# A change to a kernel

A Trainium2 kernel in Tile for eight cores. Each change is traced through the code before it is run; then its result is given, and at the end why.

## The reference

~~~python
import numpy as np
import jax
import jax.numpy as jnp
def _softmax(x, axis=-1):
    return jax.nn.softmax(x, axis=axis)
def _gelu(x):
    return jax.nn.gelu(x, approximate=True)
def _silu(x):
    return jax.nn.silu(x)
def _sigmoid(x):
    return jax.nn.sigmoid(x)
def _layernorm(x, axis=-1, eps=1e-05):
    m = jnp.mean(x, axis=axis, keepdims=True)
    v = jnp.var(x, axis=axis, keepdims=True)
    return (x - m) / jnp.sqrt(v + eps)
def _scatter_add(tgt, idx, src, axis=0):
    return tgt.at[idx].add(src)
def _segment_sum(src, seg, n):
    return jax.ops.segment_sum(src, seg, n)
kernel_name = 'mk_macaron_d1_jaxref_r4_3e321f'
def setup_float32(seed: int=0):
    np.random.seed(seed)
    _w = jnp.asarray
    def _L0_attn_setup():
        import jax, jax.numpy as jnp
        import numpy as np
        D_MODEL = 256
        N_HEADS = 16
        K_TOP = 64
        D_HEAD = D_MODEL // N_HEADS
        key = jax.random.key(0)
        ks = jax.random.split(key, 9)
        B, L = (8, 1024)
        bound = 1.0 / np.sqrt(D_MODEL)
        lin = lambda k: jax.random.uniform(k, (D_MODEL, D_MODEL), jnp.float32, -bound, bound)
        vec = lambda k: jax.random.uniform(k, (D_MODEL,), jnp.float32, -bound, bound)
        return {'query': jax.random.normal(ks[0], (B, L, D_MODEL), jnp.float32), 'Wq': lin(ks[1]), 'bq': vec(ks[2]), 'Wk': lin(ks[3]), 'bk': vec(ks[4]), 'Wv': lin(ks[5]), 'bv': vec(ks[6]), 'Wo': lin(ks[7]), 'bo': vec(ks[8])}
    _L0_attn_in = _L0_attn_setup()
    def _L0_ffn_setup():
        import jax, jax.numpy as jnp
        import numpy as np
        B, S, H, E = (2, 2048, 256, 8)
        SCALE = 0.5
        key = jax.random.key(0)
        k1, k2 = jax.random.split(key)
        x = jax.random.normal(k1, (B, S, H), dtype=jnp.float32)
        gate_w = jax.random.normal(k2, (E, H), dtype=jnp.float32) * 0.02
        coeff = SCALE * (1.0 + 0.05 * jnp.arange(E, dtype=jnp.float32))
        expert_w = coeff[:, None, None] * jnp.eye(H, dtype=jnp.float32)
        return {'x': x, 'gate_w': gate_w, 'expert_w': expert_w}
    _L0_ffn_in = _L0_ffn_setup()
    _d = {'L0_attn_query': _L0_attn_in['query'], 'L0_attn_Wq': _L0_attn_in['Wq'], 'L0_attn_bq': _L0_attn_in['bq'], 'L0_attn_Wk': _L0_attn_in['Wk'], 'L0_attn_bk': _L0_attn_in['bk'], 'L0_attn_Wv': _L0_attn_in['Wv'], 'L0_attn_bv': _L0_attn_in['bv'], 'L0_attn_Wo': _L0_attn_in['Wo'], 'L0_attn_bo': _L0_attn_in['bo'], 'L0_ffn_gate_w': _L0_ffn_in['gate_w'], 'L0_ffn_expert_w': _L0_ffn_in['expert_w']}
    _x0 = _d['L0_attn_query']
    _d['L0_attn_query'] = jax.random.normal(jax.random.fold_in(jax.random.key(0), 1), (16, 1024, 256), dtype=_x0.dtype)
    del _x0
    return _d
def reference_float32(L0_attn_query, L0_attn_Wq, L0_attn_bq, L0_attn_Wk, L0_attn_bk, L0_attn_Wv, L0_attn_bv, L0_attn_Wo, L0_attn_bo, L0_ffn_gate_w, L0_ffn_expert_w):
    def _L0_attn_ref(query, Wq, bq, Wk, bk, Wv, bv, Wo, bo):
        import jax, jax.numpy as jnp
        import numpy as np
        D_MODEL = 256
        N_HEADS = 16
        K_TOP = 64
        D_HEAD = D_MODEL // N_HEADS
        B, L_q, D = query.shape
        L_k = L_q
        F_q = L_q // 2 + 1
        F_k = L_k // 2 + 1
        k_top = min(K_TOP, F_q)
        def proj(x, W, b):
            return (x @ W + b).reshape(B, -1, N_HEADS, D_HEAD).transpose(0, 2, 1, 3)
        q = proj(query, Wq, bq)
        k = proj(query, Wk, bk)
        v = proj(query, Wv, bv)
        q_freq = jnp.fft.rfft(q, axis=2)
        k_freq = jnp.fft.rfft(k, axis=2)
        v_freq = jnp.fft.rfft(v, axis=2)
        q_energy = jnp.abs(q_freq).mean(axis=-1)
        _, idx = jax.lax.top_k(q_energy, k_top)
        mapped_idx = jnp.clip(jnp.round(idx.astype(jnp.float32) * (F_k - 1) / (F_q - 1)).astype(jnp.int32), 0, F_k - 1)
        gather = lambda x, i: jnp.take_along_axis(x, i[..., None], axis=2)
        q_top = gather(q_freq, idx)
        k_top_freq = gather(k_freq, mapped_idx)
        v_top = gather(v_freq, mapped_idx)
        eps = 1e-08
        attn_score = (q_top.real * k_top_freq.real).sum(-1) / (D_HEAD ** 0.5 + eps)
        attn = jax.nn.softmax(attn_score, axis=-1)[..., None]
        q_mean_freq = q_freq.mean(axis=2, keepdims=True)
        out_freq = jnp.broadcast_to(q_mean_freq, (B, N_HEADS, F_q, D_HEAD))
        src = (attn * v_top.real).astype(out_freq.dtype)
        bi = jnp.arange(B)[:, None, None]
        hi = jnp.arange(N_HEADS)[None, :, None]
        out_freq = out_freq.at[bi, hi, idx].set(src)
        out_time = jnp.fft.irfft(out_freq, n=L_q, axis=2)
        out = out_time.transpose(0, 2, 1, 3).reshape(B, L_q, D)
        return out @ Wo + bo
    def _L0_ffn_ref(x, gate_w, expert_w):
        import jax, jax.numpy as jnp
        import numpy as np
        B, S, H, E = (2, 2048, 256, 8)
        SCALE = 0.5
        scores = jnp.einsum('bsh,eh->bse', x, gate_w)
        chosen = jnp.argmax(scores, axis=-1)
        onehot = jax.nn.one_hot(chosen, gate_w.shape[0], dtype=x.dtype)
        expert_out = jnp.einsum('bsh,efh->bsef', x, expert_w)
        return x + jnp.einsum('bsef,bse->bsf', expert_out, onehot)
    x = L0_attn_query
    x = x + 0.5 * _L0_ffn_ref(_layernorm(x, axis=-1), L0_ffn_gate_w, L0_ffn_expert_w)
    x = x + _L0_attn_ref(_layernorm(x, axis=-1), L0_attn_Wq, L0_attn_bq, L0_attn_Wk, L0_attn_bk, L0_attn_Wv, L0_attn_bv, L0_attn_Wo, L0_attn_bo)
    x = x + 0.5 * _L0_ffn_ref(_layernorm(x, axis=-1), L0_ffn_gate_w, L0_ffn_expert_w)
    return x
_drawn_inputs = setup_float32
def setup_float32(seed=0):
    import zlib
    import numpy as np
    out = dict(_drawn_inputs(seed))
    spreads = {}
    factors = {'L0_attn_Wq': 5.775,
     'L0_attn_bq': 7.62,
     'L0_attn_Wk': 8.0,
     'L0_attn_bk': 8.0,
     'L0_attn_Wv': 8.0,
     'L0_attn_bv': 7.388,
     'L0_attn_Wo': 4.629,
     'L0_attn_bo': 2.874}
    for name, (base, spread) in spreads.items():
        noise = np.random.default_rng([zlib.crc32(name.encode()), seed]).standard_normal(out[name].shape)
        drawn = base * np.exp(spread * noise) if base else spread * noise
        out[name] = jnp.asarray(drawn.astype(out[name].dtype))
    for name, factor in factors.items():
        out[name] = (out[name] * factor).astype(out[name].dtype)
    return out
def setup_inputs():
    return {k: jnp.asarray(v).astype(jnp.bfloat16) for k, v in setup_float32(0).items()}
def reference(**inputs):
    out = reference_float32(**{k: v.astype(jnp.float32) for k, v in inputs.items()})
    return jax.tree.map(lambda v: v.astype(jnp.bfloat16), out)
~~~

## The kernel

This version passes the check below. Parts that the changes do not touch are left out, as marked.

~~~python
import numpy as np
import concourse.bass as bass
import concourse.tile as tile
from concourse import mybir
from concourse.libnrt import (
    PhysicalAddress,
    get_dma_mask_from_physical,
    logical_to_physical_core_id,
)
F32 = mybir.dt.float32
F16 = mybir.dt.float16
BF16 = mybir.dt.bfloat16
ALU = mybir.AluOpType
ACTF = mybir.ActivationFunctionType
AX = mybir.AxisListType
P = 128
L = 1024
D = 256
E = 8
NS = 8
NF = 258
TOPK = 64
QS = 1.0 / 256.0
BIG = 1.0e30
LO_IDX = [0, 1, 4, 5, 8, 9, 12, 13, 16]
def input_shard_spec():
    return {"L0_attn_query": (("core_a", "core_b", "hbm"), None, None)}
def _tokens():
    p = np.arange(P)
    tok = np.zeros((NS, P), np.int64)
    for j in range(4):
        tok[j] = 4 * p + j
        tok[4 + j] = 512 + 4 * p + j
    return tok
def _constants():
    tok = _tokens()
# ... lines 37 to 66 left out
    iv = np.zeros((P, 8, 4 * P))
# ... lines 68 to 80 left out
    iv = np.concatenate([iv.reshape(P, -1), ivx.reshape(P, -1)], axis=1)
    fwl = fw[:, LO_IDX] - fw[:, LO_IDX].astype(np.float16).astype(np.float64)
    gs = np.zeros((P, 2, 2, 64))
    ex = np.zeros((P, 2, 2, P))
    for m in range(2):
        for par in range(2):
            for c in range(P):
                r = par * 32 + 8 * m + c // 16
                gs[c, m, par, r] = 1.0
                ex[r, m, par, c] = 1.0
    ident = np.eye(P)
    flip = ident[::-1]
    flip0 = np.zeros((P, P))
    for p in range(P):
        flip0[(P - p) % P, p] = 1.0
    small = np.concatenate([ident, flip, flip0, gs.reshape(P, -1), ex.reshape(P, -1)], axis=1)
    fwc = np.concatenate([fw.reshape(P, -1), fwl.reshape(P, -1)], axis=1)
    sw = np.zeros((64, 132))
    for r in range(32):
        sw[32 + r, 128 + r // 8] = 1.0
    for r in range(64):
        sw[r, (r + 32) % 64] = 1.0
        sw[r, 64 + r] = 1.0
        sw[r, 64 + (r + 32) % 64] = 1.0
    rs = np.zeros((32, E + 4 * P))
    for r in range(32):
        rs[r, r % E] = 1.0
        rs[r, E + (r // E) * P:E + (r // E + 1) * P] = 1.0
    return rs.astype(np.float16), fwc.astype(np.float16), small.astype(np.float16), iv.astype(np.float16), sw.astype(np.float32)
def kernel(tc: tile.TileContext, ins: dict, outs: list) -> None:
    nc = tc.nc
    x = ins["L0_attn_query"]
    out = outs[0]
    rs_np, fw_np, small_np, iv_np, sw_np = _constants()
    fw_d = nc.inline_tensor(fw_np, name="c_fw")
    rs_d = nc.inline_tensor(rs_np, name="c_rs")
    small_d = nc.inline_tensor(small_np, name="c_small")
    iv_d = nc.inline_tensor(iv_np, name="c_iv")
    sw_d = nc.inline_tensor(sw_np, name="c_sw")
    NSM = small_np.shape[1]
    from contextlib import ExitStack
    with ExitStack() as es:
        ec = es.enter_context
        cp = ec(tc.tile_pool(name="consts", bufs=1))
        dp = ec(tc.tile_pool(name="dram", bufs=2, space=bass.MemoryType.DRAM))
        wk = ec(tc.tile_pool(name="work", bufs=2))
        w1 = ec(tc.tile_pool(name="work1", bufs=1))
        sm = ec(tc.tile_pool(name="small", bufs=3))
        pT = ec(tc.tile_pool(name="pT", bufs=1, space=bass.MemoryType.PSUM))
        pF = ec(tc.tile_pool(name="pF", bufs=2, space=bass.MemoryType.PSUM))
        pA = ec(tc.tile_pool(name="pA", bufs=2, space=bass.MemoryType.PSUM))
        pS = ec(tc.tile_pool(name="pS", bufs=1, space=bass.MemoryType.PSUM))
        small = cp.tile([P, NSM], F16, name="smallc")
        C0 = 3 * P
        C1 = C0 + 256 + 512
        C2 = 17 * NF
        fwt = w1.tile([P, 26 * NF], F16, tag="fwb", name="fwt")
        ident = small[:, 0:P]
        flip = small[:, P:2 * P]
        flip0 = small[:, 2 * P:C0]
        gs = small[:, C0:C0 + 256].rearrange("p (m q r) -> p m q r", m=2, q=2)
        ex = small[:, C0 + 256:C1].rearrange("p (m q r) -> p m q r", m=2, q=2)
        fw = fwt[:, 0:C2].rearrange("p (a f) -> p a f", f=NF)
        fwl = fwt[:, C2:26 * NF].rearrange("p (a f) -> p a f", f=NF)
        xin, xraw = [], []
        for b in range(2):
            xin.append(wk.tile([P, NS, D], BF16, tag="xa", bufs=4, name=f"xin{b}"))
            xraw.append(cp.tile([P, 4, D], BF16, name=f"xraw{b}"))
        def load_x(b):
            nc.sync.dma_start(out=xin[b][:, 0:4, :], in_=x[b, 0:512, :].rearrange("(p i) c -> p i c", i=4))
            nc.scalar.dma_start(out=xraw[b][:], in_=x[b, 512:1024, :].rearrange("(p i) c -> p i c", i=4))
        gw = cp.tile([E, D], BF16, name="gw")
        nc.sync.dma_start(out=gw[:], in_=ins["L0_ffn_gate_w"][:, :])
        nc.scalar.dma_start(out=small[:, 0:C0], in_=small_d[:, 0:C0])
        load_x(0)
        rsel = cp.tile([32, E + 4 * P], F16, name="rsel")
        nc.sync.dma_start(out=rsel[:], in_=rs_d[:, :])
        wld = w1.tile([P, E, 2, D], BF16, tag="xn", name="wld")
        sw = cp.tile([64, 132], F32, name="sw")
        nc.sync.dma_start(out=sw[:], in_=sw_d[:, :])
        for q in range(2):
            nc.sync.dma_start(out=wld[:, q * 4:q * 4 + 4], in_=ins["L0_ffn_expert_w"][q * 4:q * 4 + 4, :, :].rearrange("e (t p) h -> p e t h", p=P))
        load_x(1)
        wq = {}
        for nm in ("q", "k", "v", "o"):
            wq[nm] = cp.tile([P, 2, D], BF16, name=f"w{nm}")
        brow = cp.tile([P, 4, D], BF16, name="brow")
        ivt = w1.tile([P, 34 * P], F16, tag="ivb", name="iv")
        iv = ivt[:, 0:32 * P].rearrange("p (c n) -> p c n", c=8)
        ivx = ivt[:, 32 * P:34 * P].rearrange("p (c n) -> p c n", c=2)
        nc.gpsimd.memset(brow[:], 0.0)
        def late_loads(md):
            nc.sync.dma_start(out=fwt[:, 0:C2], in_=fw_d[:, 0:C2])
            nc.sync.dma_start(out=fwt[:, C2:26 * NF], in_=fw_d[:, C2:26 * NF])
            for nm in ("q", "k", "v", "o"):
                nc.sync.dma_start(out=wq[nm][:], in_=ins[f"L0_attn_W{nm}"][:, :].rearrange("(k p) c -> p k c", p=P))
            for i, nm in enumerate(("q", "k", "v", "o")):
                nc.sync.dma_start(out=brow[0:1, i, :], in_=ins[f"L0_attn_b{nm}"][:].rearrange("(a c) -> a c", a=1))
            nc.sync.dma_start(out=small[:, C0:C1], in_=small_d[:, C0:C1])
            nc.sync.dma_start(out=ivt[:], in_=iv_d[:, :])
        epst = cp.tile([P, 4], F32, name="epst")
        nc.gpsimd.memset(epst[:], -0.5)
        ewt = cp.tile([P, E], F32, name="ewt")
        for e in range(E):
            nc.gpsimd.memset(ewt[:, e:e + 1], float(E - e))
        sel = cp.tile([P, 72], BF16, name="sel")
        nc.gpsimd.memset(sel[:], 0.0)
        nc.gpsimd.memset(sel[:, 39:71].rearrange("p (s e) -> p s e", e=E)[:, :, 0:1], 1.0)
        ohTs = []
        for i in range(4):
            t = cp.tile([P, P], F16, name=f"ohT{i}")
            nc.gpsimd.memset(t[64:P, :], 0.0)
            ohTs.append(t)
        sblk = cp.tile([P, 4, D], F16, name="sblk")
        nc.gpsimd.memset(sblk[64:P], 0.0)
        bpat = cp.tile([P, 2, 2], BF16, name="bpat")
        nc.gpsimd.memset(bpat[:], 0.0)
        nc.gpsimd.memset(bpat[0:1, 0, 0:1], 1024.0)
        bm = cp.tile([P, 2], F16, name="bm")
        nc.gpsimd.memset(bm[:], 0.0)
        nc.gpsimd.memset(bm[0:1, 0:1], 1024.0 / 513.0)
        opat = cp.tile([P, P], BF16, name="opat")
        nc.gpsimd.memset(opat[:], 0.0)
        nc.gpsimd.memset(opat[0:1, 0:1], 1024.0)
        identb = cp.tile([P, P], BF16, name="identb")
        nc.vector.tensor_copy(identb[:], ident)
        gmean = cp.tile([E, 1], F32, name="gmean")
        nc.vector.tensor_reduce(gmean[:], gw[:], axis=AX.X, op=ALU.add)
        nc.vector.tensor_scalar_mul(gmean[:], gmean[:], -1.0 / D)
        gc = w1.tile([E, D], F32, tag="en", bufs=2, name="gc")
        nc.vector.tensor_scalar(gc[:], gw[:], gmean[:], None, ALU.add)
        gh = w1.tile([E, 2, D], BF16, tag="sc", bufs=2, name="gh")
        nc.vector.tensor_copy(gh[:, 0, :], gc[:])
        nc.vector.tensor_tensor(gh[:, 1, :], gc[:], gh[:, 0, :], ALU.subtract)
        G1 = E + 1
        gt = cp.tile([P, 2, 2, G1], BF16, name="gt")
        nc.gpsimd.memset(gt[:, :, 0, E:G1], 1.0 / D)
        nc.gpsimd.memset(gt[:, :, 1, E:G1], 0.0)
        ptg = pT.tile([P, 2, 2, E], BF16, tag="pt")
# ... lines 220 to 223 left out
        wt = cp.tile([P, 2, E, D], BF16, name="wt")
        def prep_w():
            for e2 in range(E // 2):
                pt = pA.tile([P, 2, 2, 512], BF16, tag="pa")
# ... lines 228 to 238 left out
        def prep_w2():
            pws = pS.tile([64, D], F32, tag="ps")
            for e in range(E):
                for k in range(2):
                    nc.tensor.matmul(pws[:], lhsT=sel[:, 7 - e:71 - e], rhs=wt[:, k, e, :],
                                     start=(e == 0 and k == 0), stop=(e == E - 1 and k == 1))
            for s in range(4):
                nc.vector.tensor_scalar(sblk[0:64, s, :], pws[:], sw[:, 128 + s:129 + s], -1.0, ALU.mult, ALU.mult)
        def stats(src, hh):
            sl = slice(hh * 4, hh * 4 + 4)
            st = sm.tile([P, 4, 6], F32, tag="bnst", bufs=6)
            mv = sm.tile([P, 4, 2], F32, tag="bnmv", bufs=6)
            for s in range(4):
                nc.vector.bn_stats(st[:, s, :], src[:, hh * 4 + s, :])
                nc.vector.bn_aggr(mv[:, s, :], st[:, s, :])
            rs = sm.tile([P, 4], F32, tag="rs", bufs=6)
            nc.gpsimd.tensor_scalar(rs[:], mv[:, :, 1], 1e-5, None, ALU.add)
            nc.gpsimd.tensor_tensor(rs[:], rs[:], epst[:], ALU.pow)
            return mv, rs
        PAIR = [0, 1, 2, 3, 4, 7, 6, 5]
        nffn = [0]
        def ffn_prep(src, idt, tdt, base, fast=0):
            xT = wk.tile([P, 2, NS * P], tdt, tag="xT")
            groups, mds = [], []
            for hh in range(2):
                pt = pT.tile([P, 2, 4 * P], tdt, tag="pt")
                for k in range(2):
                    for s in range(4):
                        nc.tensor.transpose(pt[:, k, s * P:(s + 1) * P], src[:, hh * 4 + s, k * P:(k + 1) * P], idt)
                nc.scalar.copy(xT[:, :, hh * 512:(hh + 1) * 512], pt[:])
                ps = pT.tile([P, 4, G1], F32, tag="pt")
                for s in range(4):
                    o = (hh * 4 + s) * P
                    for k in range(2):
                        for v in range(2):
                            nc.tensor.matmul(ps[:, s, :], lhsT=xT[:, k, o:o + P], rhs=gt[:, k, v, :],
                                             start=(k == 0 and v == 0), stop=(k == 1 and v == 1))
                mx = sm.tile([P, 4, 1], F32, tag="mx")
                oh = sm.tile([P, 4, E], F32, tag="oh")
                oh16 = sm.tile([P, 2, 4, E], F16, tag="oh16")
                nc.vector.tensor_reduce(mx[:], ps[:, :, 0:E], axis=AX.X, op=ALU.max)
                nc.vector.tensor_tensor(oh[:], ps[:, :, 0:E], mx[:].broadcast_to([P, 4, E]), ALU.is_ge)
                nc.vector.tensor_tensor(oh[:], oh[:], ewt[:].unsqueeze(1).broadcast_to([P, 4, E]), ALU.mult)
                nc.vector.tensor_reduce(mx[:], oh[:], axis=AX.X, op=ALU.max)
                nc.vector.tensor_tensor(oh16[:, 0], oh[:], mx[:].broadcast_to([P, 4, E]), ALU.is_equal)
                nc.vector.tensor_tensor(oh16[:, 1], oh16[:, 0], ps[:, :, E:G1].broadcast_to([P, 4, E]), ALU.mult)
                po = pT.tile([8 * E, P], F16, tag="pt")
                nc.tensor.transpose(po[:], oh16[:].rearrange("p v s e -> p (v s e)"), ident)
                ohT = ohTs[nffn[0] % 4]
                nffn[0] += 1
                nc.vector.tensor_copy(ohT[0:64, :], po[:])
                mk = wk.tile([P, 4, E, P], F16, tag="mk", bufs=3)
                if hh < fast:
                    bd = w1.tile([32, E, P], F16, tag="bd")
                    nc.vector.tensor_tensor(bd[:], ohT[0:32, :].unsqueeze(1).broadcast_to([32, E, P]),
                                            rsel[:, 0:E].unsqueeze(2).broadcast_to([32, E, P]), ALU.mult)
                    for s in range(4):
                        pm = pA.tile([P, 2, 512], F32, tag="pa")
                        for h in range(2):
                            nc.tensor.matmul(pm[:, h, :], lhsT=rsel[:, E + s * P:E + (s + 1) * P],
                                             rhs=bd[:, h * 4:h * 4 + 4, :], start=True, stop=True)
                        nc.scalar.copy(mk[:, s], pm[:].rearrange("p h (e n) -> p (h e) n", n=P))
                else:
                    md = dp.tile([4 * E, P], F16, tag="md", bufs=4)
                    mds.append(md)
                    nc.sync.dma_start(out=md[:], in_=ohT[0:4 * E, :])
                    nc.sync.dma_start(out=mk[:].rearrange("p s e n -> p (s e n)"),
                                      in_=md[:].rearrange("r n -> (r n)").partition_broadcast(P))
                groups.append((ohT, mk))
            return xT, tdt, src, base, groups, (mds + [None])[0]
        def ffn_mm(st, dst, hh, done=None):
            xT, tdt, src, base, groups, _ = st
            ohT, mk = groups[hh]
            mv, rs = stats(src, hh)
            hr = sm.tile([P, 4], F32, tag="hr", bufs=6)
            hs = sm.tile([P, 4], F32, tag="hs", bufs=6)
            hb = sm.tile([P, 4], F32, tag="hb", bufs=6)
            nc.vector.tensor_scalar_mul(hr[:], rs[:], 0.5)
            nc.vector.tensor_scalar(hs[:], rs[:], 0.5, 1.0, ALU.mult, ALU.add)
            nc.vector.scalar_tensor_tensor(hb[:], mv[:, :, 0], -0.5, rs[:], ALU.mult, ALU.mult)
            for s in range(4):
                nc.scalar.activation(base[:, hh * 4 + s, :], src[:, hh * 4 + s, :], ACTF.Identity,
                                     bias=hb[:, s:s + 1], scale=hs[:, s:s + 1])
            for sp in range(2):
                py = pF.tile([P, 2, D], F32, tag="py")
                for s2 in range(2):
                    s = sp * 2 + s2
                    o = (hh * 4 + s) * P
                    xm = wk.tile([P, 2, E, P], tdt, tag="xm", bufs=3)
                    for k in range(2):
                        nc.vector.tensor_tensor(xm[:, k], xT[:, k, o:o + P].unsqueeze(1).broadcast_to([P, E, P]), mk[:, s], ALU.mult)
                    for k in range(2):
                        for e in range(E):
                            nc.tensor.matmul(py[:, s2, :], lhsT=xm[:, k, e, :], rhs=wt[:, k, e, :],
                                             start=(k == 0 and e == 0), stop=False)
                    nc.tensor.matmul(py[:, s2, :], lhsT=ohT[:], rhs=sblk[:, s, :], start=False, stop=True)
                for s2 in range(2):
                    s = sp * 2 + s2
                    nc.vector.scalar_tensor_tensor(dst[:, hh * 4 + s, :], py[:, s2, :], hr[:, s:s + 1],
                                                   base[:, hh * 4 + s, :], ALU.mult, ALU.add)
                if done:
                    done(sp)
        def attn(b, x1, x2):
            xn = w1.tile([P, NS, D], F32, tag="xn")
            S32 = w1.tile([P, 4, D], F32, tag="S32")
            S = w1.tile([P, 4, D], F16, tag="S")
            Sl = w1.tile([P, 4, D], F16, tag="Sl")
            Dl = w1.tile([P, 4, D], F16, tag="Dl")
            D32 = w1.tile([P, D], F32, tag="D32")
            D0l = w1.tile([P, D], F16, tag="D0l")
            for hh in range(2):
                mv, rs = stats(x1, hh)
                nb = sm.tile([P, 4], F32, tag="nb")
                nc.vector.scalar_tensor_tensor(nb[:], mv[:, :, 0], -1.0, rs[:], ALU.mult, ALU.mult)
                for s in ((0, 1, 2, 3) if hh == 0 else (0, 3, 2, 1)):
                    q = PAIR[hh * 4 + s]
                    nc.scalar.activation(xn[:, q, :], x1[:, hh * 4 + s, :], ACTF.Identity,
                                         bias=nb[:, s:s + 1], scale=rs[:, s:s + 1])
# ... lines 357 to 368 left out
            FT, FL = [], []
            for m in range(2):
                ft = w1.tile([P, 2, 2, NF], F16, tag=f"ft{m}")
                fl = w1.tile([P, 2, NF], F16, tag=f"fl{m}")
                cs = slice(m * P, (m + 1) * P)
                for ri in range(2):
                    pa = pA.tile([P, 2, 512], F32, tag="pa")
# ... lines 376 to 397 left out
            def proj(w, bi, m, ri):
                pa = pA.tile([P, 2, 512], F32, tag="pa")
# ... lines 400 to 414 left out
            for m in range(2):
                pr = proj("q", 0, m, 0)
                qs = w1.tile([P, 2, NF], F32, tag=f"qs{m}")
                nc.vector.tensor_scalar_mul(qs[:], pr[:, :, 0:NF], QS)
                Qs.append(qs)
                qr = sm.tile([P, 1], F32, tag="qr", bufs=4)
                nc.vector.tensor_copy(qr[:], pr[:, 1, 256:257])
                qre.append(qr)
                sqr = wk.tile([P, 2, NF], F32, tag="sqr")
                nc.scalar.activation(sqr[:], pr[:, :, 0:NF], ACTF.Square, scale=QS)
                pi = proj("q", 0, m, 1)
                sqi = wk.tile([P, 2, NF], F32, tag="sqi", bufs=1)
                nc.scalar.activation(sqi[:], pi[:, :, 0:NF], ACTF.Square, scale=QS)
                qi = sm.tile([P, 1], F32, tag="qi", bufs=4)
# ... lines 429 to 431 left out
                mag = wk.tile([P, 2, NF], F16, tag="mag")
                nc.scalar.activation(mag[:], sqr[:], ACTF.Sqrt, scale=64.0)
                mags.append(mag)
            for m in range(2):
                pk = proj("k", 1, m, 0)
                pd = wk.tile([P, 2, NF], F32, tag="pd")
                nc.vector.tensor_tensor(pd[:], pk[:, :, 0:NF], Qs[m][:], ALU.mult)
                prods.append(pd)
            pe_ = pS.tile([64, NF], F32, tag="ps")
# ... lines 441 to 444 left out
            en = w1.tile([64, NF], F32, tag="en", bufs=2)
# ... lines 446 to 448 left out
            psc = pS.tile([64, NF], F32, tag="ps")
            for m in range(2):
                for par in range(2):
                    nc.tensor.matmul(psc[:], lhsT=gs32[:, m, par, :], rhs=prods[m][:, par, :],
                                     start=(m == 0 and par == 0), stop=(m == 1 and par == 1))
            sc = w1.tile([64, NF], F32, tag="sc", bufs=2)
            nc.scalar.copy(sc[:], psc[:])
            V = []
            for m in range(2):
                pv = proj("v", 2, m, 0)
                v = w1.tile([P, 2, NF], F16, tag=f"v{m}", bufs=2)
                nc.scalar.copy(v[:], pv[:, :, 0:NF])
                V.append(v)
            yield
            vals = sm.tile([64, TOPK], F32, tag="vals")
            cur = en
            for r in range(TOPK // 8):
                nc.vector.max(vals[:, r * 8:r * 8 + 8], cur[:])
                if r < TOPK // 8 - 1:
                    nxt = wk.tile([64, NF], F32, tag="enw")
                    nc.vector.match_replace(nxt[:], vals[:, r * 8:r * 8 + 8], cur[:], -2.0)
                    cur = nxt
            pw = pS.tile([64, TOPK], F32, tag="ps")
            nc.tensor.matmul(pw[:], lhsT=sw[:, 0:64], rhs=vals[:], start=True, stop=True)
            mrg = sm.tile([64, TOPK], F32, tag="mrg")
            thr = sm.tile([64, 1], F32, tag="thr")
            nc.vector.tensor_copy(mrg[:], pw[:])
            mr2 = sm.tile([64, TOPK], F32, tag="mr2")
            nc.vector.tensor_tensor(mr2[:], vals[:], rev(mrg[:]), ALU.max)
            nc.vector.tensor_reduce(thr[:], mr2[:], axis=AX.X, op=ALU.min)
            nm = w1.tile([P, NF], F16, tag="nm")
            at = w1.tile([P, NF], F16, tag="at")
            nc.gpsimd.memset(nm[64:128, :], 0.0)
            nc.gpsimd.memset(at[64:128, :], 0.0)
            pen = w1.tile([64, NF], F32, tag="pen")
            nc.vector.tensor_scalar(pen[:], en[:], thr[:], -BIG, ALU.is_lt, ALU.mult)
            nc.vector.tensor_tensor(pen[:], pen[:], sc[:], ALU.add)
            gm = sm.tile([64, 2], F32, tag="gm")
            nc.vector.tensor_reduce(gm[:, 0:1], pen[:], axis=AX.X, op=ALU.max)
            pg = pS.tile([64, 1], F32, tag="ps")
            nc.tensor.matmul(pg[:], lhsT=sw[:, 0:64], rhs=gm[:, 0:1], start=True, stop=True)
            csc = (1.0 / QS) / (16.0 ** 0.5 + 1e-8)
            nc.vector.tensor_tensor(gm[:, 1:2], gm[:, 0:1], pg[:], ALU.max)
            gb = sm.tile([64, 1], F32, tag="gb")
            nc.vector.tensor_scalar_mul(gb[:], gm[:, 1:2], -csc)
            nc.vector.tensor_scalar(nm[0:64, :], en[:], thr[:], None, ALU.is_lt)
            exv = w1.tile([64, NF], F32, tag="exv")
            sr = sm.tile([64, 1], F32, tag="sr")
            nc.scalar.activation(exv[:], pen[:], ACTF.Exp, bias=gb[:], scale=csc, accum_out=sr[:])
            OF, nmq = [], []
            for m in range(2):
                of = w1.tile([P, 2, 2, NF], F16, tag=f"of{m}")
                nq = w1.tile([P, 2, NF], F16, tag=f"nq{m}")
                for par in range(2):
                    pnm = pF.tile([P, 2 * D], F32, tag="py")
# ... lines 504 to 508 left out
            pz = pS.tile([64, 1], F32, tag="ps")
            nc.tensor.matmul(pz[:], lhsT=sw[:, 64:128], rhs=sr[:], start=True, stop=True)
            zi = sm.tile([64, 1], F32, tag="zi")
# ... lines 512 to 514 left out
            for m in range(2):
                t1 = wk.tile([P, 2, NF], F16, tag="t1")
                for par in range(2):
                    pat = pF.tile([P, 2 * D], F32, tag="py")
# ... lines 519 to 522 left out
                oo = w1.tile([P, P], F16, tag=f"oo{m}")
# ... lines 524 to 527 left out
            Z = w1.tile([P, 9, D], F16, tag="Z")
            for cs in ((0, 8, 1, 2), (3, 4, 5, 6), (7,)):
                pz2 = pA.tile([P, 4, D], F32, tag="pa")
# ... lines 531 to 545 left out
            x2f = w1.tile([P, 4, D], F16, tag="x2f")
            for sp in range(2):
                py = pA.tile([P, 2, 2, D], F32, tag="pa")
# ... lines 549 to 558 left out
                od = wk.tile([P, 2, D], F32, tag="od")
                nc.scalar.copy(od[:], py[:, 1])
                lh = w1.tile([P, 2, 2, D], F32, tag="S32")
# ... lines 562 to 567 left out
            for h in range(2):
                pf = pT.tile([P, 2, D], F32, tag="pt")
# ... lines 570 to 575 left out
        x1s, x2s, x3s = [], [], []
        for b in range(2):
            x1s.append(wk.tile([P, NS, D], F32, tag="x1", name=f"x1_{b}"))
            x2s.append(wk.tile([P, NS, D], F16, tag="xa", bufs=4, name=f"x2_{b}"))
        for b in range(2):
            x3s.append(wk.tile([P, NS, D], BF16, tag="xa", bufs=4, name=f"x3_{b}"))
        rbs = [nc.dram_tensor(f"rbuf{g}", [8, 512, D], BF16) for g in range(2)]
        pid = nc.sync.partition_id()
        is0 = pid == 0
        full = out[:, :, :].rearrange("(r b) n c -> b r n c", b=2)
        def finish(b, g):
            rb = rbs[g]
            rows = slice(g * 512, (g + 1) * 512)
            x3 = x3s[b][:, g * 4:g * 4 + 4, :]
            gather(tc, nc, x3.rearrange("p i c -> p (i c)"), rb[:],
                   lambda r: rb[r, :, :].rearrange("(p i) c -> p (i c)", i=4))
            nc.sync.dma_start(out=out[b, rows, :].rearrange("(p i) c -> p i c", i=4), in_=x3, cond=is0)
            nc.sync.dma_start(out=full[b, 1:8, rows, :], in_=rb[1:8, :, :], cond=is0)
        RB = ["xn", "fwb", "ivb", "xn"]
        def finish2(b, g, h):
            n = g * 2 + h
            rb = w1.tile([P, 7, 2 * D], BF16, tag=RB[n], name=f"rb{n}")
            x3 = x3s[b][:, n * 2:n * 2 + 2, :].rearrange("p i c -> p (i c)")
            gather(tc, nc, x3, rb[:], lambda r: rb[:, r - 1, :])
            oa = out[:, :, :]
            off = oa.offset + b * L * D + (g * 512 + 2 * h) * D
            nc.sync.dma_start(out=bass.AP(oa.tensor, off, [[4 * D, P], [1, 2 * D]]), in_=x3, cond=is0)
            nc.sync.dma_start(out=bass.AP(oa.tensor, off + 2 * L * D, [[4 * D, P], [2 * L * D, 7], [1, 2 * D]]),
                              in_=rb[:], cond=is0)
        def flips(b):
            pf = pA.tile([P, 4, D], F32, tag="pa")
            for s in range(4):
                nc.tensor.matmul(pf[:, s, :], lhsT=(flip0 if s == 0 else flip), rhs=xraw[b][:, s, :], start=True, stop=True)
            nc.scalar.copy(xin[b][:, 4:8, :], pf[:])
        flips(0)
        prep_w()
        pa_ = ffn_prep(xin[0], identb[:], BF16, x1s[0], fast=2)
        prep_w2()
        late_loads(pa_[5])
        gs32 = cp.tile([P, 2, 2, 64], F32, name="gs32")
        nc.gpsimd.tensor_copy(gs32[:], gs)
        flips(1)
        pb_ = ffn_prep(xin[1], identb[:], BF16, x1s[1])
        A = attn(0, x1s[0], x2s[0])
        B = attn(1, x1s[1], x2s[1])
        ffn_mm(pa_, x1s[0], 0)
        ffn_mm(pa_, x1s[0], 1)
        next(A)
        ffn_mm(pb_, x1s[1], 0)
        next(A)
        ffn_mm(pb_, x1s[1], 1)
        next(A)
        next(A)
        next(B)
        next(B)
        next(B)
        next(A)
        next(A)
        pa_ = ffn_prep(x2s[0], ident, F16, x1s[0])
        next(B)
        next(B)
        next(B)
        pb_ = ffn_prep(x2s[1], ident, F16, x1s[1], fast=2)
        for g in range(2):
            ffn_mm(pa_, x3s[0], g)
            finish(0, g)
        for g in range(2):
            ffn_mm(pb_, x3s[1], g, lambda h: finish2(1, g, h))
def rev(ap):
    st, n = ap.ap[-1]
    return bass.AP(ap.tensor, ap.offset + st * (n - 1), [list(a) for a in ap.ap[:-1]] + [[-st, n]])
def gather(tc, nc, x3, rb, slot):
    with tc.collective(replica_groups=[list(range(8))], shared_outs=[rb], sems=1, alternate_barrier_sems=True) as cc:
        (recv,) = cc.sems
# ... lines 650 to 663 left out
~~~

## The check

Each version is built for the chip and then run in the instruction-level simulator with its race detector on. The run must end, and the outputs must be finite and agree with the reference within bounds. A version can fail by a data race, a semaphore race, a deadlock, NaN or inf, wrong values, a read of memory that it has not written, or a refusal by the build. The simulator fills memory that was never written with NaN and refuses most reads of bytes that still belong to an earlier tile. Tile gives a tile its slot at its first write; tiles of one tag take their slots in the order in which the code first writes them, while other ready work may be reordered; a deadlock over slots is found when the kernel is built.

## Change 1, to the kernel above

~~~diff
--- before.py
+++ after.py
@@ -21,6 +21,7 @@
 NF = 258
 TOPK = 64
 QS = 1.0 / 256.0
+NT = 15
 BIG = 1.0e30
 LO_IDX = [0, 1, 4, 5, 8, 9, 12, 13, 16]
 def input_shard_spec():
@@ -93,7 +94,7 @@
     flip0 = np.zeros((P, P))
     for p in range(P):
         flip0[(P - p) % P, p] = 1.0
-    small = np.concatenate([ident, flip, flip0, gs.reshape(P, -1), ex.reshape(P, -1)], axis=1)
+    small = np.concatenate([ident, flip, flip0, np.triu(np.ones((P, P)), 1), gs.reshape(P, -1), ex.reshape(P, -1)], axis=1)
     fwc = np.concatenate([fw.reshape(P, -1), fwl.reshape(P, -1)], axis=1)
     sw = np.zeros((64, 132))
     for r in range(32):
@@ -106,14 +107,20 @@
     for r in range(32):
         rs[r, r % E] = 1.0
         rs[r, E + (r // E) * P:E + (r // E + 1) * P] = 1.0
-    return rs.astype(np.float16), fwc.astype(np.float16), small.astype(np.float16), iv.astype(np.float16), sw.astype(np.float32)
+    rt = np.zeros((P, E + E * E + NT))
+    rt[:, 0:E] = 128.0 * np.arange(E)
+    for e in range(E):
+        rt[:, E + e * E:E + e * E + e] = 128.0
+    rt[:, E + E * E:] = 128.0 * np.arange(NT)
+    return rt.astype(np.float32), rs.astype(np.float16), fwc.astype(np.float16), small.astype(np.float16), iv.astype(np.float16), sw.astype(np.float32)
 def kernel(tc: tile.TileContext, ins: dict, outs: list) -> None:
     nc = tc.nc
     x = ins["L0_attn_query"]
     out = outs[0]
-    rs_np, fw_np, small_np, iv_np, sw_np = _constants()
+    rt_np, rs_np, fw_np, small_np, iv_np, sw_np = _constants()
     fw_d = nc.inline_tensor(fw_np, name="c_fw")
     rs_d = nc.inline_tensor(rs_np, name="c_rs")
+    rt_d = nc.inline_tensor(rt_np, name="c_rt")
     small_d = nc.inline_tensor(small_np, name="c_small")
     iv_d = nc.inline_tensor(iv_np, name="c_iv")
     sw_d = nc.inline_tensor(sw_np, name="c_sw")
@@ -131,13 +138,14 @@
         pA = ec(tc.tile_pool(name="pA", bufs=2, space=bass.MemoryType.PSUM))
         pS = ec(tc.tile_pool(name="pS", bufs=1, space=bass.MemoryType.PSUM))
         small = cp.tile([P, NSM], F16, name="smallc")
-        C0 = 3 * P
+        C0 = 4 * P
         C1 = C0 + 256 + 512
         C2 = 17 * NF
         fwt = w1.tile([P, 26 * NF], F16, tag="fwb", name="fwt")
         ident = small[:, 0:P]
         flip = small[:, P:2 * P]
-        flip0 = small[:, 2 * P:C0]
+        flip0 = small[:, 2 * P:3 * P]
+        upper = small[:, 3 * P:C0]
         gs = small[:, C0:C0 + 256].rearrange("p (m q r) -> p m q r", m=2, q=2)
         ex = small[:, C0 + 256:C1].rearrange("p (m q r) -> p m q r", m=2, q=2)
         fw = fwt[:, 0:C2].rearrange("p (a f) -> p a f", f=NF)
@@ -145,7 +153,7 @@
         xin, xraw = [], []
         for b in range(2):
             xin.append(wk.tile([P, NS, D], BF16, tag="xa", bufs=4, name=f"xin{b}"))
-            xraw.append(cp.tile([P, 4, D], BF16, name=f"xraw{b}"))
+            xraw.append(w1.tile([P, 4, D], BF16, tag=("x2f", "Z")[b], name=f"xraw{b}"))
         def load_x(b):
             nc.sync.dma_start(out=xin[b][:, 0:4, :], in_=x[b, 0:512, :].rearrange("(p i) c -> p i c", i=4))
             nc.scalar.dma_start(out=xraw[b][:], in_=x[b, 512:1024, :].rearrange("(p i) c -> p i c", i=4))
@@ -169,6 +177,12 @@
         iv = ivt[:, 0:32 * P].rearrange("p (c n) -> p c n", c=8)
         ivx = ivt[:, 32 * P:34 * P].rearrange("p (c n) -> p c n", c=2)
         nc.gpsimd.memset(brow[:], 0.0)
+        rt = cp.tile([P, E + E * E + NT], F32, name="rt")
+        nc.scalar.dma_start(out=rt[:], in_=rt_d[:, :])
+        ones = cp.tile([P, P], F16, name="ones")
+        nc.gpsimd.memset(ones[:], 1.0)
+        zer = cp.tile([P, D], F16, name="zer")
+        nc.gpsimd.memset(zer[:], 0.0)
         def late_loads(md):
             nc.sync.dma_start(out=fwt[:, 0:C2], in_=fw_d[:, 0:C2])
             nc.sync.dma_start(out=fwt[:, C2:26 * NF], in_=fw_d[:, C2:26 * NF])
@@ -257,36 +271,39 @@
             return mv, rs
         PAIR = [0, 1, 2, 3, 4, 7, 6, 5]
         nffn = [0]
+        def route(src, idt, tdt, xT, hh):
+            pt = pT.tile([P, 2, 4 * P], tdt, tag="pt")
+            for k in range(2):
+                for s in range(4):
+                    nc.tensor.transpose(pt[:, k, s * P:(s + 1) * P], src[:, hh * 4 + s, k * P:(k + 1) * P], idt)
+            nc.scalar.copy(xT[:, :, hh * 512:(hh + 1) * 512], pt[:])
+            ps = pT.tile([P, 4, G1], F32, tag="pt")
+            for s in range(4):
+                o = (hh * 4 + s) * P
+                for k in range(2):
+                    for v in range(2):
+                        nc.tensor.matmul(ps[:, s, :], lhsT=xT[:, k, o:o + P], rhs=gt[:, k, v, :],
+                                         start=(k == 0 and v == 0), stop=(k == 1 and v == 1))
+            mx = sm.tile([P, 4, 1], F32, tag="mx")
+            oh = sm.tile([P, 4, E], F32, tag="oh")
+            oh16 = sm.tile([P, 2, 4, E], F16, tag="oh16")
+            nc.vector.tensor_reduce(mx[:], ps[:, :, 0:E], axis=AX.X, op=ALU.max)
+            nc.vector.tensor_tensor(oh[:], ps[:, :, 0:E], mx[:].broadcast_to([P, 4, E]), ALU.is_ge)
+            nc.vector.tensor_tensor(oh[:], oh[:], ewt[:].unsqueeze(1).broadcast_to([P, 4, E]), ALU.mult)
+            nc.vector.tensor_reduce(mx[:], oh[:], axis=AX.X, op=ALU.max)
+            nc.vector.tensor_tensor(oh16[:, 0], oh[:], mx[:].broadcast_to([P, 4, E]), ALU.is_equal)
+            nc.vector.tensor_tensor(oh16[:, 1], oh16[:, 0], ps[:, :, E:G1].broadcast_to([P, 4, E]), ALU.mult)
+            po = pT.tile([8 * E, P], F16, tag="pt")
+            nc.tensor.transpose(po[:], oh16[:].rearrange("p v s e -> p (v s e)"), ident)
+            ohT = ohTs[nffn[0] % 4]
+            nffn[0] += 1
+            nc.vector.tensor_copy(ohT[0:64, :], po[:])
+            return ohT, oh16
         def ffn_prep(src, idt, tdt, base, fast=0):
             xT = wk.tile([P, 2, NS * P], tdt, tag="xT")
             groups, mds = [], []
             for hh in range(2):
-                pt = pT.tile([P, 2, 4 * P], tdt, tag="pt")
-                for k in range(2):
-                    for s in range(4):
-                        nc.tensor.transpose(pt[:, k, s * P:(s + 1) * P], src[:, hh * 4 + s, k * P:(k + 1) * P], idt)
-                nc.scalar.copy(xT[:, :, hh * 512:(hh + 1) * 512], pt[:])
-                ps = pT.tile([P, 4, G1], F32, tag="pt")
-                for s in range(4):
-                    o = (hh * 4 + s) * P
-                    for k in range(2):
-                        for v in range(2):
-                            nc.tensor.matmul(ps[:, s, :], lhsT=xT[:, k, o:o + P], rhs=gt[:, k, v, :],
-                                             start=(k == 0 and v == 0), stop=(k == 1 and v == 1))
-                mx = sm.tile([P, 4, 1], F32, tag="mx")
-                oh = sm.tile([P, 4, E], F32, tag="oh")
-                oh16 = sm.tile([P, 2, 4, E], F16, tag="oh16")
-                nc.vector.tensor_reduce(mx[:], ps[:, :, 0:E], axis=AX.X, op=ALU.max)
-                nc.vector.tensor_tensor(oh[:], ps[:, :, 0:E], mx[:].broadcast_to([P, 4, E]), ALU.is_ge)
-                nc.vector.tensor_tensor(oh[:], oh[:], ewt[:].unsqueeze(1).broadcast_to([P, 4, E]), ALU.mult)
-                nc.vector.tensor_reduce(mx[:], oh[:], axis=AX.X, op=ALU.max)
-                nc.vector.tensor_tensor(oh16[:, 0], oh[:], mx[:].broadcast_to([P, 4, E]), ALU.is_equal)
-                nc.vector.tensor_tensor(oh16[:, 1], oh16[:, 0], ps[:, :, E:G1].broadcast_to([P, 4, E]), ALU.mult)
-                po = pT.tile([8 * E, P], F16, tag="pt")
-                nc.tensor.transpose(po[:], oh16[:].rearrange("p v s e -> p (v s e)"), ident)
-                ohT = ohTs[nffn[0] % 4]
-                nffn[0] += 1
-                nc.vector.tensor_copy(ohT[0:64, :], po[:])
+                ohT, _ = route(src, idt, tdt, xT, hh)
                 mk = wk.tile([P, 4, E, P], F16, tag="mk", bufs=3)
                 if hh < fast:
                     bd = w1.tile([32, E, P], F16, tag="bd")
@@ -306,9 +323,7 @@
                                       in_=md[:].rearrange("r n -> (r n)").partition_broadcast(P))
                 groups.append((ohT, mk))
             return xT, tdt, src, base, groups, (mds + [None])[0]
-        def ffn_mm(st, dst, hh, done=None):
-            xT, tdt, src, base, groups, _ = st
-            ohT, mk = groups[hh]
+        def ffn_base(src, base, hh):
             mv, rs = stats(src, hh)
             hr = sm.tile([P, 4], F32, tag="hr", bufs=6)
             hs = sm.tile([P, 4], F32, tag="hs", bufs=6)
@@ -319,6 +334,11 @@
             for s in range(4):
                 nc.scalar.activation(base[:, hh * 4 + s, :], src[:, hh * 4 + s, :], ACTF.Identity,
                                      bias=hb[:, s:s + 1], scale=hs[:, s:s + 1])
+            return hr
+        def ffn_mm(st, dst, hh, done=None):
+            xT, tdt, src, base, groups, _ = st
+            ohT, mk = groups[hh]
+            hr = ffn_base(src, base, hh)
             for sp in range(2):
                 py = pF.tile([P, 2, D], F32, tag="py")
                 for s2 in range(2):
@@ -338,6 +358,87 @@
                                                    base[:, hh * 4 + s, :], ALU.mult, ALU.add)
                 if done:
                     done(sp)
+        def ffn_grouped(src, idt, tdt, base, dst):
+            xT = wk.tile([P, 2, NS * P], tdt, tag="xT")
+            ohA = sm.tile([P, NS + 1, E], F16, tag="ohA", bufs=2)
+            nc.gpsimd.memset(ohA[:, NS:NS + 1, :], 0.0)
+            ohs = []
+            for hh in range(2):
+                ohT, oh16 = route(src, idt, tdt, xT, hh)
+                nc.vector.tensor_copy(ohA[:, hh * 4:hh * 4 + 4, :], oh16[:, 0])
+                ohs.append(ohT)
+            pr = pT.tile([P, NS + 1, E], F32, tag="pt")
+            nc.tensor.matmul(pr[:], lhsT=upper, rhs=ohA[:], start=True, stop=False)
+            for d in range(1, NS + 1):
+                nc.tensor.matmul(pr[:, d:NS + 1, :], lhsT=ones[:], rhs=ohA[:, 0:NS + 1 - d, :], start=False, stop=(d == NS))
+            w64 = sm.tile([P, E, E], F32, tag="w64", bufs=1)
+            nt = sm.tile([P, E, 1], F32, tag="nt", bufs=2)
+            bs = sm.tile([P, E, 1], F32, tag="bs", bufs=2)
+            cnt = sm.tile([P, E, 1], F32, tag="cnt", bufs=2)
+            nc.vector.tensor_copy(cnt[:], pr[:, NS, :].unsqueeze(2))
+            nc.vector.tensor_tensor(w64[:], cnt[:].broadcast_to([P, E, E]), rt[:, 0:E].unsqueeze(1).broadcast_to([P, E, E]), ALU.is_gt)
+            nc.vector.tensor_reduce(nt[:], w64[:], axis=AX.X, op=ALU.add)
+            nc.vector.tensor_tensor(w64[:], nt[:].rearrange("p e o -> p o e").broadcast_to([P, E, E]),
+                                    rt[:, E:E + E * E].rearrange("p (e f) -> p e f", f=E), ALU.mult)
+            nc.vector.tensor_reduce(bs[:], w64[:], axis=AX.X, op=ALU.add)
+            nc.vector.tensor_tensor(w64[:], pr[:, 0:NS, :], bs[:].rearrange("p e o -> p o e").broadcast_to([P, NS, E]), ALU.add)
+            nc.vector.tensor_tensor(w64[:], w64[:], ohA[:, 0:NS, :], ALU.mult)
+            nc.vector.tensor_reduce(cnt[:], w64[:], axis=AX.X, op=ALU.add)
+            pos = sm.tile([P, NS], mybir.dt.uint32, tag="pos", bufs=2)
+            nc.vector.tensor_copy(pos[:], cnt[:].rearrange("p e o -> p (e o)"))
+            xd = dp.tile([NT * P, D], tdt, tag="xd")
+            nc.sync.dma_start(out=xd[:, :].rearrange("(p t) c -> p t c", p=P), in_=zer[:].bitcast(tdt).unsqueeze(1).broadcast_to([P, NT, D]))
+            yd = dp.tile([NT * P, D], F32, tag="yd")
+            for s in range(NS):
+                nc.gpsimd.indirect_dma_start(out=xd[:, :], out_offset=bass.IndirectOffsetOnAxis(ap=pos[:, s:s + 1], axis=0),
+                                             in_=src[:, s, :], in_offset=None)
+            nc.vector.scalar_tensor_tensor(nt[:], nt[:], 128.0, bs[:], ALU.mult, ALU.add)
+            te = sm.tile([1, NT, E], F32, tag="te", bufs=1)
+            nc.vector.tensor_tensor(te[:], nt[0:1].rearrange("p e o -> p o e").broadcast_to([1, NT, E]),
+                                    rt[0:1, E + E * E:].unsqueeze(2).broadcast_to([1, NT, E]), ALU.is_le)
+            tf = sm.tile([1, NT, 1], F32, tag="tf", bufs=2)
+            nc.vector.tensor_reduce(tf[:], te[:], axis=AX.X, op=ALU.add)
+            ti = sm.tile([1, NT], mybir.dt.int32, tag="ti", bufs=2)
+            nc.vector.tensor_scalar(ti[:], tf[:].rearrange("p t o -> p (t o)"), float(E - 1), None, ALU.min)
+            yield
+            xs = wk.tile([P, NT, D], tdt, tag="mk", bufs=3)
+            nc.sync.dma_start(out=xs[:], in_=xd[:, :].rearrange("(t p) c -> p t c", p=P))
+            xsT = wk.tile([P, NT, 2, P], tdt, tag="mk", bufs=3)
+            wf = wt[:].rearrange("p k e d -> p k (e d)")
+            for t4 in range(0, NT, 4):
+                n4 = min(4, NT - t4)
+                pt = pT.tile([P, 4, 2, P], tdt, tag="pt")
+                for i in range(n4):
+                    for k in range(2):
+                        nc.tensor.transpose(pt[:, i, k, :], xs[:, t4 + i, k * P:(k + 1) * P], idt)
+                nc.scalar.copy(xsT[:, t4:t4 + n4], pt[:, 0:n4])
+                for t2 in range(t4, t4 + n4, 2):
+                    n2 = min(2, NT - t2)
+                    py = pF.tile([P, 2, D], F32, tag="py")
+                    for i in range(n2):
+                        e = nc.tensor.value_load(ti[0:1, t2 + i:t2 + i + 1], min_val=0, max_val=E - 1)
+                        for k in range(2):
+                            nc.tensor.matmul(py[:, i, :], lhsT=xsT[:, t2 + i, k, :], rhs=wf[:, k, bass.ds(e * D, D)],
+                                             start=(k == 0), stop=(k == 1))
+                    ys = wk.tile([P, 2, D], F32, tag="od")
+                    nc.scalar.copy(ys[:, 0:n2], py[:, 0:n2])
+                    nc.sync.dma_start(out=yd[t2 * P:(t2 + n2) * P, :].rearrange("(t p) c -> p t c", p=P), in_=ys[:, 0:n2])
+            yield
+            yg = wk.tile([P, NS, D], F32, tag="mk", bufs=3)
+            for hh in range(2):
+                hr = ffn_base(src, base, hh)
+                for sp in range(2):
+                    py = pF.tile([P, 2, D], F32, tag="py")
+                    for i in range(2):
+                        nc.tensor.matmul(py[:, i, :], lhsT=ohs[hh][:], rhs=sblk[:, sp * 2 + i, :], start=True, stop=True)
+                    for i in range(2):
+                        s = hh * 4 + sp * 2 + i
+                        h1 = hr[:, sp * 2 + i:sp * 2 + i + 1]
+                        nc.gpsimd.indirect_dma_start(out=yg[:, s, :], out_offset=None, in_=yd[:, :],
+                                                     in_offset=bass.IndirectOffsetOnAxis(ap=pos[:, s:s + 1], axis=0))
+                        nc.vector.scalar_tensor_tensor(base[:, s, :], py[:, i, :], h1, base[:, s, :], ALU.mult, ALU.add)
+                        nc.vector.scalar_tensor_tensor(dst[:, s, :], yg[:, s, :], h1, base[:, s, :], ALU.mult, ALU.add)
+            yield
         def attn(b, x1, x2):
             xn = w1.tile([P, NS, D], F32, tag="xn")
             S32 = w1.tile([P, 4, D], F32, tag="S32")
@@ -460,7 +561,7 @@
                 nc.scalar.copy(v[:], pv[:, :, 0:NF])
                 V.append(v)
             yield
-            vals = sm.tile([64, TOPK], F32, tag="vals")
+            vals = sm.tile([64, TOPK], F32, tag="vals", bufs=2)
             cur = en
             for r in range(TOPK // 8):
                 nc.vector.max(vals[:, r * 8:r * 8 + 8], cur[:])
@@ -470,10 +571,10 @@
                     cur = nxt
             pw = pS.tile([64, TOPK], F32, tag="ps")
             nc.tensor.matmul(pw[:], lhsT=sw[:, 0:64], rhs=vals[:], start=True, stop=True)
-            mrg = sm.tile([64, TOPK], F32, tag="mrg")
+            mrg = sm.tile([64, TOPK], F32, tag="mrg", bufs=2)
             thr = sm.tile([64, 1], F32, tag="thr")
             nc.vector.tensor_copy(mrg[:], pw[:])
-            mr2 = sm.tile([64, TOPK], F32, tag="mr2")
+            mr2 = sm.tile([64, TOPK], F32, tag="mr2", bufs=2)
             nc.vector.tensor_tensor(mr2[:], vals[:], rev(mrg[:]), ALU.max)
             nc.vector.tensor_reduce(thr[:], mr2[:], axis=AX.X, op=ALU.min)
             nm = w1.tile([P, NF], F16, tag="nm")
@@ -615,15 +716,16 @@
         gs32 = cp.tile([P, 2, 2, 64], F32, name="gs32")
         nc.gpsimd.tensor_copy(gs32[:], gs)
         flips(1)
-        pb_ = ffn_prep(xin[1], identb[:], BF16, x1s[1])
+        FB = ffn_grouped(xin[1], identb[:], BF16, x1s[1], x1s[1])
+        next(FB)
         A = attn(0, x1s[0], x2s[0])
         B = attn(1, x1s[1], x2s[1])
         ffn_mm(pa_, x1s[0], 0)
         ffn_mm(pa_, x1s[0], 1)
         next(A)
-        ffn_mm(pb_, x1s[1], 0)
+        next(FB)
         next(A)
-        ffn_mm(pb_, x1s[1], 1)
+        next(FB)
         next(A)
         next(A)
         next(B)
~~~

### Trace

1. The diff, hunk by hunk.
- `NT = 15` is added. `small` gains a 128-column strict upper triangle, and a new table `rt` of 8+64+15 = 87 columns becomes the first constant returned.
- `C0` becomes `4 * P`; `flip0` is cut at `3 * P`, and `upper` takes 3P to 4P.
- `xraw` moves from `cp` to `w1`, tags `x2f` and `Z`.
- `rt`, `ones` and `zer` are added to `cp`.
- `route` is split out of `ffn_prep`, and `ffn_base` out of `ffn_mm`.
- `ffn_grouped` is new. It uses DRAM `xd`/`yd`, tags `mk`, `od`, `xT`, `pt`, `py`, and small tags.
- `vals`, `mrg` and `mr2` go to `bufs=2`.
- The first FFN of batch 1 becomes three `next(FB)` calls.

2. Constant layout. `small` is 128 × 4 columns, then 256, then 512. With C0 = 512, `gs` is 512:768, `ex` is 768:1280 and C1 = 1280. The early scalar-queue load `small[:, 0:C0]` brings in `upper`; `late_loads` brings C0:C1. The return order matches the new unpacking. `rt` is loaded whole by its own DMA.

3. Is 15 tiles enough for any routing? The counts sum to 1024 over 8 experts. The sum of ceil(c/128) is at most 8 + 7 = 15, so the largest row is 1919 of 1920. In bounds.

4. Does the prefix count come out right? `pr` is [128, 9, 8] F32, 288 bytes, one bank. The `start=True` matmul covers all 72 columns with lhsT=`upper`, so row m gets the sum over p<m. Its ninth row is zero through the gpsimd memset. For d=1, slots 1..8 gain the totals of 0..7; for d=4, slots 4..8 gain 0..4; for d=8, slot 8 gains slot 0. Slot s then holds all earlier slots plus earlier partitions, and slot 8 holds the full count on every partition. Only the first matmul clears bits and every later one lands on written columns, so they add, as the Trainium skill's PSUM page states.

5. Positions. `cnt > 128*j` for j=0..7, summed, is ceil(cnt/128). Count 0 gives 0, 128 gives 1, 129 gives 2. The lower table gives `bs[e]` = 128 times the tiles of f<e. `w64` then holds pr+bs, masked by one-hot `ohA` and summed over E: one integer below 1920 per token, exact in fp32 and in the uint32 copy. `cnt` is overwritten only after its last old reader, and both have length 8. Each vector operation takes at most one PSUM input, `pr`.

6. Tile experts. `nt` becomes 128*nt+bs, the end row. Tile t counts the experts with end <= 128t. With ends 128, 256, 256, ..., tile 1 counts 1, expert 1. An unused last tile counts 8, clamped to 7; its rows are zero and never gathered. `ti` lies in 0..7, inside the bounds given to `value_load`.

7. Could padding rows be unwritten DRAM? The zero DMA covers `(p t)` = 128×15 rows of `xd` from a stride-0 source; the Trainium skill's DMA page lets a source repeat an element. `zer.bitcast(BF16)` keeps two bytes per element. The eight scatters follow on another queue. The queues order nothing themselves, but `xd` is a tile, so Tile places waits for write after write, and for the `xs` load after the scatters. Indices are unique within and across scatters, so the duplicate-index warning does not apply.

8. Is all of `yd` written before the gathers? t4 = 0, 4, 8 give n4 = 4; t4 = 12 gives 3. The inner starts are 0, 2, ..., 12 with n2=2, and 14 with n2=1. Rows 0..1919 are all stored. At t4=12 only `pt[:, 0:3]` is copied and at t2=14 only `py[:, 0:1]`, so nothing unwritten is read. Gathers come after the stores through the tile `yd`.

9. The matmul. `xsT[:, t, k, :]` is channels × tokens and `wf[:, k, e*256 : e*256+256]` is the same operand as the old `wt[:, k, e, :]`. The output is 256 columns; two closed groups share a bank, and the second's `first_mm` clears only bits the finished first no longer needs. `value_load` on the tensor queue reads `ti`, written by vector, a dependency Tile can see. How the builder assigns 15 registers is not shown.

10. The mean term. Stage three multiplies `ohs[hh]` by `sblk`, applies 0.5·rs, adds `base`, then adds 0.5·rs times the gathered row. That is the old expression in two steps. `ohT` indices are 0,1 for the first prep and 2,3 here; the later preps take 0,1 and then 2,3, after stage three in the code.

11. Can the `mk` tag deadlock with three slots? Sizes: mask 8192 bytes, `xs` and `xsT` 15·256·2 = 7680, `yg` 8·256·4 = 8192. First writes: pa mask 0, pa mask 1, `xs`, `xsT`, `yg`. `xsT` needs mask 0 or mask 1 gone, and `yg` the other mask or `xs` gone; both `ffn_mm(pa_, ...)` calls precede the second `next(FB)`. The later masks wait on `xs`, `xsT` and `yg`, whose readers all come earlier. No cycle.

12. Moved `xraw`. xraw0 holds 4·256·2 = 2048 bytes, equal to `x2f`; xraw1 fits in `Z`'s 4608. Both are last read by `flips(0)` and `flips(1)`, written before either attention generator starts. `vals`, `mrg` and `mr2` are made once per batch, so two slots never wait.

13. `pt` has one slot. In `route`, `ps` is last read by the mean product before `po` is written; `pr` is last read by the `w64` add before stage two's `pt`. Each closes before its successor. `pt` [128,4,2,128] BF16 is 2048 bytes, one bank, and is written by transposes of the input dtype with even unit-step runs.

14. Space, in bytes per partition. Added: 256 + 352 + 256 + 512 for constants, roughly 1570 for the small tags. Saved: 4096 for `xraw` and 3·256 = 768. The total falls.

15. Generator count: three `next(FB)` meet exactly three yields. `x1s[1]` is complete before `next(B)` reads it. `late_loads(pa_[5])` still receives None and does not use it.

16. Forecast: no fault stands after these steps. The riskiest new access is the scatter into `xd` followed by the `xs` load, closed by the zero DMA over all 1920 rows and the tile dependency. What remains open is the builder's handling of the dynamic weight offset and indirect DRAM tiles. A pass is expected.

Verdict before the run: it passes the check (chance of passing: 73 in 100).

### Result

The version passed the check.

## Why change 1 passed

A near version produced NaN or inf:

~~~text
concourse.bass_interp.WorkerFailure: Worker process crashed during simulation: 1 (exit code 1), 2 (exit code 1), 3 (exit code 1), 4 (exit code 1), 5 (exit code 1), 6 (exit code 1), 7 (exit code 1), 8 (exit code 1)
Worker 1 raised bass_rust.NonfiniteError: xd_527 has 229376 nan elements, 46.666666666666664%
(The other workers' errors are in this exception's `raised`, and on stderr.)
~~~

From that version to this one:

~~~diff
--- before.py
+++ after.py
@@ -182,4 +182,6 @@
         ones = cp.tile([P, P], F16, name="ones")
         nc.gpsimd.memset(ones[:], 1.0)
+        zer = cp.tile([P, D], F16, name="zer")
+        nc.gpsimd.memset(zer[:], 0.0)
         def late_loads(md):
             nc.sync.dma_start(out=fwt[:, 0:C2], in_=fw_d[:, 0:C2])
@@ -386,4 +388,5 @@
             nc.vector.tensor_copy(pos[:], cnt[:].rearrange("p e o -> p (e o)"))
             xd = dp.tile([NT * P, D], tdt, tag="xd")
+            nc.sync.dma_start(out=xd[:, :].rearrange("(p t) c -> p t c", p=P), in_=zer[:].bitcast(tdt).unsqueeze(1).broadcast_to([P, NT, D]))
             yd = dp.tile([NT * P, D], F32, tag="yd")
             for s in range(NS):
~~~

The riskiest place is the padding of `xd`. It has `NT * P` = 1920 rows, and the eight `indirect_dma_start` scatters write 8 × 128 = 1024 of them, one row per token. Yet `nc.sync.dma_start(out=xs[:], in_=xd[:, :]...)` loads all 1920, so 896 rows would be read unwritten.

The line that closes this is the DMA into `xd` from `zer[:].bitcast(tdt)...broadcast_to([P, NT, D])`: 128 × 15 rows of zeros, traced ahead of the scatters. `xd` is a tile, so Tile orders zero fill, scatters and load. The repeat is on the source side, which the Trainium skill's DMA page allows.

The near version differs only by `zer`, its memset and that DMA. Its message fits the count exactly: 229376 NaN elements are 896 rows of 256, and 229376 of 491520 is 46.67%. So the scatters filled exactly 1024 distinct rows, and the rest was the simulator's fill. The message names `xd_527` but not the reader, likely the `xs` load.

The deciding rule, that memory never written holds NaN, is the checker's, stated with the check. What a chip's DRAM would hold there was not run.

The trace in hindsight. The forecast was right. Step 7 decided it: it asked whether padding rows could be unwritten, counted the zero DMA as 128×15 rows and named the tile dependency. Step 3's bound of 15 tiles recounts. Step 11 is false on one point: four later masks share the three slots, so only three of them wait on `xs`, `xsT` and `yg`. The fourth waits on the first of the four, which `ffn_mm(pa_, x3s[0], 0)` reads later in the code. The kernel before the change has that same wait and also passed, so the step's conclusion of no cycle stands.

The pass settles step 16's doubts about the dynamic weight offset and the indirect DRAM tiles, as well as step 9's open point on the 15 `value_load` registers, for build and simulator only; a chip was not run. Step 7's ordering rests on Tile tracking indirect DMAs into a DRAM tile, which the clean run supports for this kernel.

To carry over. Where tokens are scattered into a buffer padded to whole tiles and the buffer is then loaded whole, count the rows written against the rows read, and find the write that fills the remainder before the scatter.
